# A change to a kernel

A Trainium2 kernel in raw Bass. Each change is traced through the code before it is run; then its result is given, and at the end why.

## The inputs

From the reference program:

~~~python
kernel_name = 'mk_perceiver_d2_seqx_r4_8c0ce6'
~~~

The reference program's inputs, by name, type and shape:

~~~text
x: float32 [2, 256, 256]
ctx_1024: float32 [2, 4096, 256]
mask_1x1xSxS2_ik1: int32 [1, 1, 256, 4096]
L0_xattn_wq: float32 [256, 256]
L0_xattn_wk: float32 [256, 256]
L0_xattn_wv: float32 [256, 256]
L0_xattn_wo: float32 [256, 256]
L0_xattn_rel_bias: float32 [32, 16]
L0_attn_W_in: float32 [256, 1024]
L0_attn_conv_w: float32 [512, 1, 4]
L0_attn_conv_b: float32 [512]
L0_attn_W_x: float32 [512, 33]
L0_attn_A_log: float32 [512, 16]
L0_attn_D_param: float32 [512]
L0_attn_W_out: float32 [512, 256]
L0_ffn_W_r: float32 [256, 256]
L0_ffn_W_k: float32 [256, 256]
L0_ffn_W_v: float32 [256, 256]
L0_ffn_mu_r: float32 [256]
L0_ffn_mu_k: float32 [256]
L1_xattn_Wq: float32 [256, 256]
L1_xattn_bq: float32 [256]
L1_xattn_Wk: float32 [256, 256]
L1_xattn_bk: float32 [256]
L1_xattn_Wv: float32 [256, 256]
L1_xattn_bv: float32 [256]
L1_xattn_Wo: float32 [256, 256]
L1_xattn_bo: float32 [256]
L1_attn_time_decay: float32 [256]
L1_attn_time_first: float32 [256]
L1_attn_key_w: float32 [256, 256]
L1_attn_value_w: float32 [256, 256]
L1_attn_recep_w: float32 [256, 256]
L1_attn_out_w: float32 [256, 256]
L1_ffn_w_gate: float32 [1024, 256]
L1_ffn_w_up: float32 [1024, 256]
L1_ffn_w_down: float32 [256, 1024]
~~~

## The kernel

This version passes the check below. Parts that the changes do not touch are left out, as marked.

~~~python
from contextlib import ExitStack
import numpy as np
import concourse.bass as bass
from concourse import mybir
F32 = mybir.dt.float32
BF16 = mybir.dt.bfloat16
I32 = mybir.dt.int32
ALU = mybir.AluOpType
ACT = mybir.ActivationFunctionType
AX = mybir.AxisListType
B, T, D = 2, 256, 256
S = 4096
H, DH = 16, 16
R = B * T
RT = R // 128
KC = D // 128
CH = 512
NCH = B * S // CH
HG = 4
NG = H // HG
NT = S // 128
QT = NT // 4
VW = DH + 1
ROWS = 6 * DH
KROWS = ROWS + 3
DI = 512
DC = DI // 128
NS = 16
NB = 32
TW = 384
RW = 640
VEC = 640
FI = 1024
FC = FI // 128
MASKED = -1e20
MASKED_BF16 = -(173 / 128) * 2.0 ** 66
PIECES = 16
SUMMED = PIECES + 13
KEEP = SUMMED + 1
KEPT = KEEP + 4
SHOWN = KEPT + 4
LOWEST = -3.0e38
ROUND = 12582912.0
EPS = 1e-5
UNITS = 2 * HG * (S // CH)
STEPS = 2 * NG
UNITS_AT = (((1, 1, 1),) + ((1, 2, 2), (1, 1, 2)) * 6 + ((1, 0, 1), (1, 1, 2), (0, 0, 1)),
            ((1, 2, 1), (1, 2, 1), (1, 2, 1), (1, 2, 2)) * 3 + ((1, 2, 1), (0, 0, 1), (1, 1, 2), (1, 1, 2)))
OWN = 13
ROWS_AT = 14
def total(L, j0, j1):
    return sum(map(sum, UNITS_AT[L][j0:j1]))
LEAD = [total(L, OWN, NT // 2) for L in range(2)]
DONE = [total(L, OWN, ROWS_AT) for L in range(2)]
def units_at(L, k, j, part):
    first = total(L, OWN if j >= OWN else 0, j) + sum(UNITS_AT[L][j][:part])
    first, k = (first, k + 2) if j >= OWN else (first + LEAD[L], k + 1)
    return [(k, first + m) for m in range(UNITS_AT[L][j][part] if k < STEPS else 0)]
def rows_before(L, k):
    return min(UNITS * (k + 1) + DONE[L], UNITS * STEPS)
def bank_turn(L, n):
    return n + max(0, n - DONE[L]) // UNITS
def masked_by_act(k, i):
    return i % 2 == 1 and i % 8 != 1
def masked_upto(k, i):
    return sum(masked_by_act(kk, ii) for kk in range(k + 1) for ii in range(i + 1 if kk == k else NT))
def unit(u):
    q, r = divmod(u, UNITS // 4)
    hh, r = divmod(r, 4)
    tt, c2 = divmod(r, 2)
    return q, hh, tt, 2 * q + c2
def build(nc, A, out):
    ctx = ExitStack()
    with ctx:
        def sb(name, shape, dt):
            return ctx.enter_context(nc.sbuf_tensor(name, shape, dt))
        sems = {}
        def sem(name):
            if name not in sems:
                sems[name] = ctx.enter_context(nc.semaphore(name))
            return sems[name]
        k_dram = [nc.dram_tensor(f"k_parts{L}", (H, 3 * DH, B * S), BF16, kind="Internal").ap() for L in range(2)]
        v_dram = [nc.dram_tensor(f"v_ones{L}", (NG, 128, B * NT * HG * VW), F32, kind="Internal").ap() for L in range(2)]
        q_dram = [nc.dram_tensor(f"q_parts{L}", (3, H * DH, R), BF16, kind="Internal").ap() for L in range(2)]
        keep_dram = nc.dram_tensor("keep_rows", (4, 128), F32, kind="Internal").ap()
        bias_dram = nc.dram_tensor("bias_vectors", (H, 128 + 2 * VEC), F32, kind="Internal").ap()
        x = sb("x", [128, RT, D], F32)
        xn = sb("xn", [128, RT, D], F32)
        xnT = sb("xnT", [128, KC, R], F32)
        wo_pad = sb("wo_pad", [128, NG, D], F32)
        identf = sb("identf", [128, 128], F32)
        identb = sb("identb", [128, 128], BF16)
        lessb = sb("lessb", [128, 128], BF16)
        zsel = sb("zsel", [128, HG], F32)
        onesf = sb("onesf", [128, 128], F32)
        bcself = sb("bcself", [96, 32], F32)
        bcsel = sb("bcsel", [96, 32], BF16)
        stats = sb("stats", [128, RT, 6], F32)
        mv = sb("mv", [128, RT, 2], F32)
        vare = sb("vare", [128, RT], F32)
        nhalf = sb("nhalf", [128, RT], F32)
        rstd = sb("rstd", [128, RT], F32)
        mx = sb("mx", [128, 8, 8], F32)
        mneg = sb("mneg", [128, 8], F32)
        mres = sb("mres", [128, 8], F32)
        mparts = sb("mparts", [128, 3, 8], BF16)
        zr = sb("zr", [128, 64], F32)
        cols = sb("cols", [128, 64], F32)
        fsc = sb("fsc", [128, 48], F32)
        acoef = sb("acoef", [128, DC * NS], F32)
        Kz = [sb(f"Kz{b}", [128, HG, S], BF16) for b in range(B)]
        Tz = sb("Tz", [128, H * 3 * CH], BF16)
        Vz = sb("Vz", [128, B, NT * HG * VW], F32)
        Qz = sb("Qz", [128, H * R], BF16)
        Pz = sb("Pz", [128, 8960], F32)
        OT = sb("OT", [128, NG, R], F32)
        PS = ctx.enter_context(nc.psum_tensor("PS", [128, 8, 512], F32))
        K0, K1 = (Kz[b][:, :, :].rearrange("p h s -> p (h s)").bitcast(F32) for b in range(B))
        Vf = Vz[:, :, :].rearrange("p a b -> p (a b)")
        Qf = Qz[:, :].bitcast(F32)
        OTf = OT[:, :, :].rearrange("p g r -> p (g r)")
        junk = Pz[:, 8192:8960].bitcast(BF16).rearrange("p (a n) -> p a n", a=3)
        def probs(i):
            return Pz[:, 1024 * (i % 4):1024 * (i % 4) + 1024]
        def tile3(zone, o, c, n):
            return zone[:, o:o + c * n].rearrange("p (c n) -> p c n", c=c)
        Tf = Tz[:, 0:4 * S].bitcast(F32)
        ctxf = [tile3(Tf, 1024 * n, KC, CH) for n in range(4)]
        def ctxb(L, i, s):
            return Pz[:, 1024 * s:1024 * s + 1024].rearrange("p (k s) -> p k s", k=KC) if L else ctxf[(2 * i + s) % 4]
        def ctx_sem(L, i, s):
            return (sem(f"kv_ctx{s}"), 16 * (i + NCH // 4 + 1)) if L else (sem(f"kv_ctx{(2 * i + s) % 4}"), 16 * ((2 * i + s) // 4 + 1))
        def kb(s, half, part):
            o = 2048 + 1536 * s + 256 * (3 * half + part)
            return Pz[:, o:o + 256].bitcast(BF16)
        def kres(half):
            return Pz[:, 5120 + 512 * half:5632 + 512 * half]
        def vb(s):
            return Pz[:, 6144 + 1088 * s:6144 + 1088 * s + 1088].rearrange("p (g w) -> p g w", g=NG)
        wk = [tile3(Tf, 4096, KC, D), tile3(K0, 0, KC, D)]
        wv = [tile3(Tf, 4608, KC, D), tile3(K0, 512, KC, D)]
        wq = [tile3(Tf, 5120, KC, D), tile3(Pz, 1536, KC, D)]
        win = tile3(K0, 1536, KC, 2 * DI)
        wx = tile3(K0, 3584, DC, 2 * NS + 1)
        wout = tile3(K0, 3716, DC, D)
        wr = tile3(Pz, 0, KC, D)
        wkey = tile3(Pz, 512, KC, D)
        wval = tile3(Pz, 1024, KC, D)
        relb = Pz[0:NB, 0:H]
        onehot = Pz[0:NB, 64:64 + 2 * VEC]
        bvec = OTf[0:H, 128:128 + 2 * VEC]
        bpad = Tf[0:H, 5632:5632 + 128 + 2 * VEC]
        bias_rows = Tz[:, 4 * S:4 * S + 2 * HG * RW].bitcast(F32).rearrange("p (h n) -> p h n", n=RW)
        bias_cols = Tz[:, 4 * S + 2 * HG * RW:4 * S + 2 * HG * (RW + TW)].bitcast(F32).rearrange("p (h n) -> p h n", n=TW)
        bjunk = Pz[:, 8320:8320 + CH].bitcast(BF16).rearrange("p (a n) -> p a n", a=2)
        qf = [tile3(K1, 0, 2, R), tile3(Pz, 2048, 2, R)]
        qr = [tile3(K1, 1024, 2, R), tile3(Pz, 3072, 2, R)]
        qpart = [[tile3(z, o + 512 * a, 2, R // 2).bitcast(BF16) for a in range(3)] for z, o in ((K1, 2048), (Qf, 2560))]
        bo_row = Pz[:, 8640:8896]
        maskall = Tz[:, 0:4 * S]
        masks = Tz[:, 0:2 * S].rearrange("p (t s) -> p t s", t=2)
        maskTs = Tz[:, 2 * S:4 * S].rearrange("p (i t) -> p i t", i=NT)
        pairs = maskTs.rearrange("p (i two) t -> p i two t", two=2)
        qsel = Tz[:, 22528:22528 + 3 * HG * ROWS].rearrange("p (n r) -> p n r", r=ROWS)
        keepcol = cols[:, 52:54]
        keepcolq = cols[:, 54:56]
        keeprow = Pz[:, 6144:6144 + T]
        keepq = Pz[:, 8192:8192 + T]
        rowsum = Pz[:, 4096:8192].rearrange("p (t s) -> p t s", t=2)
        shown = Pz[:, 4096:8192].bitcast(I32).rearrange("p (i t) -> p i t", t=T)
        gateq = Tz[:, 4 * S:4 * S + KC * FI].rearrange("p (k n) -> p k n", k=KC)
        upq = Tz[:, 4 * S + KC * FI:4 * S + 2 * KC * FI].rearrange("p (k n) -> p k n", k=KC)
        downq = Tz[:, 4 * S + 2 * KC * FI:4 * S + 2 * KC * FI + FC * D].rearrange("p (k n) -> p k n", k=FC)
        maski = [Pz[:, 4096 + 1024 * s:5120 + 1024 * s].bitcast(I32) for s in range(2)]
        XW = T + 3
        xin = K1[:, 0:DC * B * XW].rearrange("p (m b t) -> p m b t", m=DC, b=B)
        xc = tile3(K1, 2072, DC, R)
        uu = tile3(K1, 4120, DC, R)
        dt = K1[:, 6168:6680]
        abar = [PS[:, 2 + m_ % 2, :] for m_ in range(DC)]
        dbx = [tile3(Vf, 2048, DC, R), tile3(K1, 2072, DC, R)]
        res = tile3(Qf, 0, DC, R)
        Bc = [Qf[:, 2048:2560], Qf[:, 2560:3072]]
        tmp = Qf[:, 3072:3584]
        tmp2 = Qf[:, 3584:4096]
        hc = tile3(OTf, 0, DC, R)
        bcp = Tz[0:96, 24064:24576]
        bt32 = Pz[0:32, 8320:8576].bitcast(BF16)
        yg = tile3(K1, 0, DC, R)
        ysum = [PS[:, m_, :] for m_ in range(2)] + \
            [Tz[:, 4 * S + 1024 * m_:4 * S + 1024 * m_ + 1024].bitcast(F32) for m_ in range(2)]
        xr = tile3(Vf, 0, KC, R)
        xk = tile3(Vf, 1024, KC, R)
        rg = tile3(Vf, 2048, RT, D)
        ka = tile3(Qf, 0, KC, R)
        kq = tile3(Qf, 1024, KC, R)
        gated = tile3(Qf, 2048, RT, D)
        CB, CD, CW = 0, 4, 8
        CMR, CMK, CNR, CNK = 24, 26, 28, 30
        CBQ, CBK, CBV = 32, 34, 36
        CTD, CTF, CDP = 40, 42, 44
        def col(c):
            return cols[:, c:c + 1]
        block = ctx.enter_context(nc.Block())
        chain = [0]
        def mark(i_):
            chain[0] += 1
            i_.then_inc(sem("dve_chain"), 1)
        def settle(e):
            e.wait_ge(sem("dve_chain"), chain[0])
        def link(e, i_):
            mark(i_)
            settle(e)
        def kv_load(e, L, i, s):
            e.dma_start(ctxb(L, i, s), A["ctxT"][bass.ds(2 * i + s, 1)].rearrange("o p k s -> (o p) k s"))\
                .then_inc(ctx_sem(L, i, s)[0], 16)
        def kv_load_ahead(e, L, i, s):
            e.wait_ge(sem("kv_vps"), 2 * (2 * i + s + NCH * L + 1))
            kv_load(e, L, i + 1, s)
        def kv_store(e, L, i, s):
            c = 2 * i + s
            for half in range(2):
                e.wait_ge(sem(f"kv_lo{half}"), c + NCH * L + 2)
                for part in range(3):
                    dst = k_dram[L].rearrange("h (a d) s -> h a d s", a=3)[8 * half:8 * half + 8, part, :, bass.ds(c * CH, CH)]
                    e.dma_start(dst, kb(s, half, part)).then_inc(sem(f"kv_kstored{s}"), 16)
            e.wait_ge(sem("kv_vcopied"), 4 * (c + NCH * L) + 6)
            w = 4 * HG * VW
            g0 = 1 - L
            e.dma_start(v_dram[L].rearrange("g p w -> p g w")[:, g0:NG, bass.ds(c * w, w)], vb(s)[:, g0:NG, :])\
                .then_inc(sem(f"kv_vstored{s}"), 16)
        def kv_pe(e, L, i, s, between=None):
            c = 2 * i + s + NCH * L
            e.wait_ge(*ctx_sem(L, i, s))
            for half in range(2):
                e.wait_ge(sem(f"kv_lo{half}" if L else f"kv_res{half}"), c + 1)
                for k in range(KC):
                    m = e.matmul(PS[:, 4 + half, :], wk[L][:, k, half * 128:half * 128 + 128], ctxb(L, i, s)[:, k, :],
                                 start=(k == 0), stop=(k == KC - 1))
                m.then_inc(sem(f"kv_kps{half}"), 1)
                if between:
                    between(2 * half)
                e.wait_ge(sem("kv_vcopied"), 4 * c + 2 * half + 2)
                for st in range(2):
                    t = 2 * half + st
                    for k in range(KC):
                        m = e.matmul(PS[:, 6, st * D:st * D + D], ctxb(L, i, s)[:, k, t * 128:t * 128 + 128], wv[L][:, k, :],
                                     start=(k == 0), stop=(k == KC - 1))
                m.then_inc(sem("kv_vps"), 1)
                if between:
                    between(2 * half + 1)
        def kv_value_tile(s, half, st):
            t = 2 * half + st
            to = vb(s).rearrange("p g (t h w) -> p g t h w", t=4, w=VW)[:, :, t, :, 0:DH]
            return to, PS[:, 6, st * D:st * D + D].rearrange("p (g h d) -> p g h d", g=NG, d=DH)
        def kv_own_values(c, half, st):
            b, t = divmod(4 * c + 2 * half + st, NT)
            return Vz[:, b, t * HG * VW:(t + 1) * HG * VW].rearrange("p (h w) -> p h w", w=VW)[:, :, 0:DH]
        def kv_act_hi(e, L, i, s, half):
            c = 2 * i + s + NCH * L
            if half == 0:
                e.wait_ge(sem(f"kv_kstored{s}"), 96 * (i + NCH // 2 * L + 1))
            e.wait_ge(sem(f"kv_kps{half}"), c + 1)
            e.activation(kb(s, half, 0), PS[:, 4 + half, :], ACT.Identity,
                         bias=col(CBK + half) if L else 0.0).then_inc(sem(f"kv_hi{half}"), 1)
# ... lines 266 to 280 left out
        def kv_act_mid(e, i, s, half):
            c = 2 * i + s
            e.wait_ge(sem(f"kv_res{half}"), c + 2)
            e.activation(kb(s, half, 1), kres(half), ACT.Identity).then_inc(sem(f"kv_mid{half}"), 1)
        def kv_pe_less(e, i, s, half, part):
            e.wait_ge(sem(f"kv_{('hi', 'mid')[part]}{half}"), 2 * i + s + NCH + 1)
            e.matmul(PS[:, 4 + half, :], lessb[:, :], kb(s, half, part), start=False, stop=(part == 1),
                     skip_group_check=True).then_inc(sem(f"kv_res{half}"), 1)
        def kv_act_rest(e, i, s, half, part):
            e.wait_ge(sem(f"kv_res{half}"), 2 * (2 * i + s) + NCH + 1 + part)
            e.activation(kb(s, half, part), PS[:, 4 + half, :], ACT.Identity, bias=col(CBK + half))\
                .then_inc(sem(f"kv_{('hi', 'mid', 'lo')[part]}{half}"), 1)
# ... lines 293 to 303 left out
        def kv_dve(e, i, s, between=None):
            c = 2 * i + s
            for half in range(2):
                if between and half == 0:
                    between(0)
                e.wait_ge(sem(f"kv_hi{half}"), c + 1)
# ... lines 310 to 316 left out
        def kv_pool(e, i, s):
            c = 2 * i + s
            for half in range(2):
                e.wait_ge(sem(f"kv_mid{half}"), c + 1)
                e.tensor_tensor(kb(s, half, 2), kres(half), kb(s, half, 1), ALU.subtract)\
                    .then_inc(sem(f"kv_lo{half}"), 1)
        def kv_begin(e, L):
            for s in range(2):
                v = vb(s).rearrange("p g (t w) -> p g t w", w=VW)
                for g in range(NG):
                    e.memset(v[:, g, :, DH:VW], 1.0).then_inc(sem("kv_ones"), 1)
            if L == 0:
                e.memset(Vf.rearrange("p (t w) -> p t w", w=VW)[:, :, DH:VW], 1.0).then_inc(sem("kv_ones"), 1)
            e.wait_ge(sem("kv_ones"), 2 * NG * (L + 1) + 1)
        def kv_credits(e):
            for half in range(2):
                e.sem_inc(sem(f"kv_res{half}"), 1)
                e.sem_inc(sem(f"kv_lo{half}"), 1)
            e.sem_inc(sem("kv_vcopied"), 2)
            for s in range(2):
                e.sem_inc(sem(f"kv_kstored{s}"), 96)
                e.sem_inc(sem(f"kv_vstored{s}"), 16)
# ... lines 339 to 357 left out
        def ln_pool(e, k):
            for h in range(2):
                e.wait_ge(sem("ln_var"), 2 * k + h + 1)
                e.tensor_tensor(rstd[:, 2 * h:2 * h + 2], vare[:, 2 * h:2 * h + 2], nhalf[:, 2 * h:2 * h + 2], ALU.pow)\
                    .then_inc(sem("ln_rstd"), 1)
        def keep_busy(e, n, bank=6):
            for _ in range(n):
                e.matmul(PS[:, bank, :].rearrange("p (a n) -> p a n", n=128), identb[:, :],
                         identb[:, :].unsqueeze(1).broadcast_to([128, 4, 128]), start=True, stop=True,
                         skip_group_check=True)
        def ln_pe(e, k):
            for r in range(RT):
                e.wait_ge(sem("ln_norm"), RT * k + r + 1)
                for c in range(KC):
                    m = e.transpose(PS[:, c, r * 128:r * 128 + 128], xn[:, r, c * 128:c * 128 + 128], identf[:, :])
                    if r == RT - 1:
                        m.then_inc(sem("ln_tps"), 1)
            if k:
                keep_busy(e, 5)
        def ln_act(e, k):
            e.wait_ge(sem("ln_tps"), 2 * k + 1)
            e.activation(xnT[:, 0, :], PS[:, 0, :], ACT.Identity).then_inc(sem("ln_T"), 1)
        def q_pe(e, L, k):
            e.wait_ge(sem("ln_T"), 2 * (k + 1))
            e.wait_ge(sem(f"ld_wq{L}"), 16)
            for half in range(2):
                for c in range(KC):
                    m = e.matmul(PS[:, 2 + half, :], wq[L][:, c, half * 128:half * 128 + 128], xnT[:, c, :],
                                 start=(c == 0), stop=(c == KC - 1))
                m.then_inc(sem("q_ps"), 1)
        def q_dve_first(e):
            for half in range(2):
                e.wait_ge(sem("q_ps"), half + 1)
                mark(e.tensor_copy(qf[0][:, half, :], PS[:, 2 + half, :]))
            settle(e)
            e.tensor_copy(qpart[0][0], qf[0]).then_inc(sem("q_part"), 1)
            e.wait_ge(sem("q_part"), 1)
            link(e, e.tensor_tensor(qr[0], qf[0], qpart[0][0], ALU.subtract))
            e.tensor_copy(qpart[0][1], qr[0]).then_inc(sem("q_part"), 1)
            e.wait_ge(sem("q_part"), 2)
            e.tensor_tensor(qpart[0][2], qr[0], qpart[0][1], ALU.subtract).then_inc(sem("q_part"), 1)
        def q_dve_scaled(e, half):
            e.wait_ge(sem("q_ps"), 2 + half + 1)
            mark(e.scalar_tensor_tensor(out=qf[1][:, half, :].rearrange("p (b t) -> p b t", b=B),
                                        in0=PS[:, 2 + half, :].rearrange("p (b t) -> p b t", b=B),
                                        scalar=col(CBQ + half), in1=keepq.unsqueeze(1).broadcast_to([128, B, T]),
                                        op0=ALU.add, op1=ALU.mult))
        def q_dve_parts(e, half):
            f, r = qf[1][:, half, :], qr[1][:, half, :]
            p = [qpart[1][a][:, half, :] for a in range(3)]
            n = 3 + 3 * half
            settle(e)
            e.tensor_copy(p[0], f).then_inc(sem("q_part"), 1)
            e.wait_ge(sem("q_part"), n + 1)
            link(e, e.tensor_tensor(r, f, p[0], ALU.subtract))
            e.tensor_copy(p[1], r).then_inc(sem("q_part"), 1)
            e.wait_ge(sem("q_part"), n + 2)
            e.tensor_tensor(p[2], r, p[1], ALU.subtract).then_inc(sem("q_part"), 1)
        QBANK = (0, 1, 2, 0)
        def q_pool_tables(e):
            e.memset(qsel, 0.0).then_inc(sem("c_pool"), 1)
            e.wait_ge(sem("c_pool"), 4)
            own = identb[:, 0:HG * DH].rearrange("p (h d) -> p h d", d=DH).unsqueeze(2)
            for part, (r0, n) in enumerate(((0, 3), (3, 2), (5, 1))):
                to = qsel.rearrange("p (h a) (r d) -> p h a r d", a=3, d=DH)[:, :, part, r0:r0 + n, :]
                e.tensor_copy(to, own.broadcast_to([128, HG, n, DH])).then_inc(sem("c_pool"), 1)
        def q_pe_place(e, hh):
            if hh == 0:
                e.wait_ge(sem("c_pool"), 7)
            if hh == 3:
                e.wait_ge(sem("q_loaded0"), 6 * 16 + 24)
            for part in range(3):
                e.wait_ge(sem("q_part"), 3 + part + 1)
                m = e.matmul(PS[0:ROWS, QBANK[hh], :], qsel[:, 3 * hh + part, :], qpart[1][part][:, 0, :],
                             start=(part == 0), stop=(part == 2))
            m.then_inc(sem("q_ps"), 1)
        def q_act_place(e):
            for hh in range(HG):
                e.wait_ge(sem("q_ps"), 4 + hh + 1)
                e.activation(Qz[0:ROWS, hh * R:hh * R + R], PS[0:ROWS, QBANK[hh], :], ACT.Identity)\
                    .then_inc(sem("q_loaded0"), 24)
        def q_store_first(e):
            for part in range(3):
                e.wait_ge(sem("q_part"), part + 1)
                e.dma_start(q_dram[0][part].rearrange("(h p) r -> p h r", h=2), qpart[0][part])\
                    .then_inc(sem("q_stored"), 16)
        def q_store_half(e, half):
            for part in range(3):
                e.wait_ge(sem("q_part"), 3 + 3 * half + part + 1)
                e.dma_start(q_dram[1][part].rearrange("(h p) r -> h p r", h=2)[half], qpart[1][part][:, half, :])\
                    .then_inc(sem("q_stored"), 16)
        def q_load(e, L, g):
            e.wait_ge(sem("q_stored"), 3 * 16 * (2 + g // 2 if L else 1))
            for rows, part in enumerate([0, 0, 0, 1, 1, 2]):
                to = Qz[DH * rows:DH * rows + DH, HG * R * g:HG * R * g + HG * R].rearrange("p (h r) -> p h r", h=HG)
                of = q_dram[L][part, HG * DH * g:HG * DH * g + HG * DH, :].rearrange("(h d) r -> d h r", d=DH)
                e.dma_start(to, of).then_inc(sem(f"q_loaded{g}"), 16)
        UBANK = (4, 5, 7)
        def at_group(g, scale, more=0):
            return g[0] * scale + (g[1] * scale + more)
        def at_step(L, g, b, scale, more=0):
            return at_group(g, 2 * scale, (2 * NG * L + b) * scale + more)
        def at_load_keys(e, L, g, b, q):
            w = S // 4
            for rows in (3 * DH, 2 * DH, DH):
                r0 = {3: 0, 2: 3, 1: 5}[rows // DH] * DH
                src = k_dram[L][bass.ds(at_group(g, HG), HG), 0:rows, b * S + q * w:b * S + q * w + w]
                e.dma_start(Kz[b][r0:r0 + rows, :, q * w:q * w + w], src.rearrange("h r s -> r h s"))\
                    .then_inc(sem(f"at_k{b}{q}"), 16)
        def at_load_values(e, L, g, b, q):
            w = QT * HG * VW
            o = b * NT * HG * VW + q * w
            src = v_dram[L][bass.ds(at_group(g, 1), 1), :, o:o + w].rearrange("g p w -> (g p) w")
            e.dma_start(Vz[:, b, q * w:q * w + w], src).then_inc(sem(f"at_v{b}{q}"), 16)
        def at_load(e, L, g, b, also=None):
            for q in range(4):
                e.wait_ge(sem("at_pv"), at_step(L, g, b, NT, QT * (q + 1) + 4 - 2 * NT))
                at_load_keys(e, L, g, b, q)
                at_load_values(e, L, g, b, q)
                if also:
                    also(q)
        def unit_bank(L, k, u):
            return UBANK[bank_turn(L, UNITS * k + u) % 3]
        def rows_bank(L, k):
            return UBANK[(rows_before(L, k) + k) % 3]
        def at_count(L, k, scale, more=0):
            return (STEPS * L + k) * scale + more
        def at_pe_unit(e, L, k, u, bank=None):
            g, b = divmod(k, 2)
            q, hh, tt, c = unit(u)
            if u % (UNITS // 4) == 0:
                e.wait_ge(sem(f"at_k{b}{q}"), 48 * (NG * L + g + 1))
            if L == 1 and k == 0:
                if u < UNITS // 4 and u % 4 == 0:
                    e.wait_ge(sem("q_loaded0"), 6 * 16 + 24 * (u // 4 + 1))
            elif b == 0 and u == 0:
                e.wait_ge(sem(f"q_loaded{g}"), 6 * 16 * (L + 1))
            n = UNITS * k + u
            since = (n - DONE[L]) % UNITS if n >= UNITS + DONE[L] else UNITS
            if since == 2:
                e.wait_ge(sem("at_qrows"), at_count(L, k - 1, 2, 2))
            else:
                e.wait_ge(sem("at_seen"), at_count(L, k, UNITS, u + 1 + (since < 2)))
            o = (HG * g + hh) * R + b * T + tt * 128
            e.matmul(PS[:, unit_bank(L, k, u) if bank is None else bank, :], Qz[0:ROWS, o:o + 128],
                     Kz[b][0:ROWS, hh, c * CH:c * CH + CH], start=True, stop=True).then_inc(sem("at_unit"), 1)
        def at_pe_rows(e, L, k):
            e.wait_ge(sem("at_mparts"), at_count(L, k, 1, 1))
            e.wait_ge(sem("at_seen"), at_count(L, 0, UNITS, rows_before(L, k) + 1))
            for hh in range(HG):
                p0 = 96 - 32 * (hh // 2)
                for tt in range(2):
                    o = (hh % 2) * T + tt * 128
                    m = e.matmul(PS[p0:p0 + 3, rows_bank(L, k), o:o + 128], mparts[:, :, 2 * hh + tt], identb[:, :],
                                 start=True, stop=True)
            m.then_inc(sem("at_rows"), 1)
        def at_pe_scores(e, L, k, i):
            g, b = divmod(k, 2)
            if i == 0:
                e.wait_ge(sem("at_qrows"), at_count(L, k, 2, 2))
            e.wait_ge(sem("at_exp"), at_count(L, k, NT, i + 1))
            for hh in range(HG):
                bank = 2 * (i % 2) + hh // 2
                o = (hh % 2) * T
                if L == 1 and hh % 2 == 0 and i % 2 and not masked_by_act(k, i):
                    e.matmul(PS[:, bank, :].rearrange("p (h t) -> p h t", h=2), identb[:, :],
                             maskTs[:, i:i + 1, :].broadcast_to([128, 2, T]), start=True, stop=False,
                             skip_group_check=True)
                elif hh == 0 and L == 1 and i % 2:
                    e.wait_ge(sem("at_masked"), masked_upto(k, i))
                q = (HG * g + hh) * R + b * T
                m = e.matmul(PS[:, bank, o:o + T], Kz[b][0:KROWS, hh, i * 128:i * 128 + 128], Qz[0:KROWS, q:q + T],
                             start=(L == 0 or i % 2 == 0), stop=True, skip_group_check=True)
            m.then_inc(sem("at_scores"), 1)
        def at_pe_values(e, L, k, i):
            g, b = divmod(k, 2)
            if i == 0:
                e.wait_ge(sem("at_ocopied"), at_count(L, k, 1, 2))
            if i % QT == 0:
                if L == g == 0:
                    e.wait_ge(sem("kv_vcopied"), 4 * NCH + 2)
                else:
                    e.wait_ge(sem(f"at_v{b}{i // QT}"), 16 * (NG * L + g))
            if L == 1 and i % 2 == 0:
                e.wait_ge(sem("at_capped"), at_count(0, k, NT // 2, i // 2 + 1))
            else:
                e.wait_ge(sem("at_exp"), at_count(L, k, NT, i + 3))
            for hh in range(HG):
                o = (i * HG + hh) * VW
                m = e.matmul(PS[32 * hh:32 * hh + VW, 6, 0:T], Vz[:, b, o:o + VW],
                             probs(i)[:, hh * T:hh * T + T], start=(i == 0), stop=(i == NT - 1),
                             skip_group_check=True)
            m.then_inc(sem("at_pv"), 1)
        def at_pe_units(e, L, k, j, part):
            for kk, u in units_at(L, k, j, part):
                at_pe_unit(e, L, kk, u)
        def at_pe_step(e, L, k):
            for j in range(NT // 2):
                if j == ROWS_AT and k + 1 < STEPS:
                    at_pe_rows(e, L, k + 1)
                for part in range(2):
                    at_pe_units(e, L, k, j, part)
                    if j < NT // 2 - 1:
                        at_pe_scores(e, L, k, 2 * j + 2 + part)
                    elif k + 1 < STEPS:
                        at_pe_scores(e, L, k + 1, part)
                if k == STEPS - 1:
                    fin_pe_early(e, L, j)
                for part in range(2):
                    at_pe_values(e, L, k, 2 * j + part)
                at_pe_units(e, L, k, j, 2)
        def at_dve_unit(e, L, k, u, bank=None):
            g, b = divmod(k, 2)
            q, hh, tt, c = unit(u)
            ps = PS[:, unit_bank(L, k, u) if bank is None else bank, :]
            if L == 0 and b == 0 and u == 0:
                e.wait_ge(sem("bias_rows"), 16 * (g + 1))
            e.wait_ge(sem("at_unit"), at_count(L, k, UNITS, u + 1))
            to = mx[:, 2 * hh + tt, c:c + 1]
            if L == 0 and c == 0:
                o = RW - CH - 128 * (1 - tt)
                e.sem_inc(sem("at_turn"), 1)
                e.tensor_tensor_reduce(bjunk[:, u // 2 % 2, :], ps, bias_rows[:, hh, o:o + CH][:, ::-1], 1.0, LOWEST,
                                       ALU.add, ALU.max, to).then_inc(sem("at_seen"), 1)
            elif L == 0:
                e.tensor_reduce(to, ps, AX.X, ALU.max).then_inc(sem("at_seen"), 1)
            else:
                e.sem_inc(sem("at_turn"), 1)
                e.tensor_tensor_reduce(junk[:, u % 3, :], ps, masks[:, tt, c * CH:c * CH + CH], 1.0, LOWEST,
                                       ALU.add, ALU.max, to).then_inc(sem("at_seen"), 1)
        def at_dve_bias(e, k, i):
            if k % 2 == 0 and i == 0:
                e.wait_ge(sem("bias_cols"), 16 * (k // 2 + 1))
            t0 = 128 if i == 2 else 0
            o = TW // 3 * i
            e.wait_ge(sem("at_scores"), at_count(0, k, NT, i + 1))
            for half in range(2):
                ps = PS[:, 2 * (i % 2) + half, :].rearrange("p (h t) -> p h t", t=T)[:, :, t0:T]
                e.tensor_tensor(ps, ps, bias_cols[:, 2 * half:2 * half + 2, o:o + T - t0][:, :, ::-1], ALU.add)\
                    .then_inc(sem("at_biased"), 1)
        def at_dve_units(e, L, k, j, part):
            for kk, u in units_at(L, k, j, part):
                at_dve_unit(e, L, kk, u)
        def at_dve_step(e, L, k):
            for j in range(NT // 2):
                if j == OWN and k + 1 < STEPS:
                    at_dve_top(e, L, k + 1)
                for part in range(2):
                    at_dve_units(e, L, k, j, part)
                    if L == 0 and j == 0 and part == 0:
                        at_dve_bias(e, k, 2)
                    if L == 0 and j == NT // 2 - 1 and k + 1 < STEPS:
                        at_dve_bias(e, k + 1, part)
                at_dve_units(e, L, k, j, 2)
        def at_dve_top(e, L, k):
            e.wait_ge(sem("at_seen"), at_count(L, k, UNITS, UNITS + 3))
            e.tensor_reduce(mneg[:, :], mx[:, :, :], AX.X, ALU.max, negate=True).then_inc(sem("at_top"), 1)
            e.wait_ge(sem("at_top"), at_count(L, k, 4, 1))
            e.tensor_reduce(mparts[:, 0, :], mneg[:, :].unsqueeze(2), AX.X, ALU.max).then_inc(sem("at_top"), 1)
            e.wait_ge(sem("at_top"), at_count(L, k, 4, 2))
            e.tensor_tensor(mres[:, :], mneg[:, :], mparts[:, 0, :], ALU.subtract).then_inc(sem("at_top"), 1)
            e.wait_ge(sem("at_top"), at_count(L, k, 4, 3))
            e.tensor_reduce(mparts[:, 1, :], mres[:, :].unsqueeze(2), AX.X, ALU.max).then_inc(sem("at_top"), 1)
            e.wait_ge(sem("at_top"), at_count(L, k, 4, 4))
            e.tensor_tensor(mparts[:, 2, :], mres[:, :], mparts[:, 1, :], ALU.subtract)\
                .then_inc(sem("at_mparts"), 1)
        def at_act_rows(e, L, k):
            g, b = divmod(k, 2)
            e.wait_ge(sem("at_rows"), at_count(L, k, 1, 1))
            for m_ in range(2):
                p0 = 96 - 32 * m_
                o = (HG * g + 2 * m_) * R
                to = Qz[96:99, o:o + 2 * R].rearrange("p (h r) -> p h r", h=2)
                e.activation(to[:, :, b * T:b * T + T], PS[p0:p0 + 3, rows_bank(L, k), :].rearrange("p (h t) -> p h t", h=2),
                             ACT.Identity).then_inc(sem("at_qrows"), 1)
        def at_act_out(e, L, k):
            g, b = divmod(k, 2)
            e.wait_ge(sem("at_pv"), at_count(L, k, NT, NT + 4))
            if L == 1:
                e.wait_ge(sem("wq_done"), 1)
            e.activation(OT[:, g, b * T:b * T + T], PS[:, 6, 0:T], ACT.Identity).then_inc(sem("at_ocopied"), 1)
        def at_act_step(e, L, k):
            for i in range(NT):
                if i == NT - 2 and k + 1 < STEPS:
                    at_act_rows(e, L, k + 1)
                e.wait_ge(sem("at_scores"), at_count(L, k, NT, i + 1))
                e.wait_ge(sem("at_pv"), at_count(L, k, NT, i + 1))
                if i == 2 and k == 0:
                    for s in range(2):
                        e.wait_ge(sem(f"kv_kstored{s}"), 96 * (NCH // 2 * (L + 1) + 1))
                        e.wait_ge(sem(f"kv_vstored{s}"), 16 * (NCH // 2 * (L + 1) + 1))
                if L == 0 and i < 3:
                    for half in range(2):
                        e.wait_ge(sem("at_biased"), at_count(0, k, 6, 2 * i + half + 1))
                        m = e.activation(probs(i)[:, half * 512:half * 512 + 512], PS[:, 2 * (i % 2) + half, :], ACT.Exp)
                else:
                    m = e.activation(probs(i), PS[:, 2 * (i % 2):2 * (i % 2) + 2, :].rearrange("p a n -> p (a n)"), ACT.Exp)
                m.then_inc(sem("at_exp"), 1)
                if L == 1 and i + 2 < NT and masked_by_act(k, i + 2):
                    e.wait_ge(sem("at_exp"), at_count(L, k, NT, i + 3))
                    e.activation(PS[:, 2:4, :].rearrange("p a (h t) -> p (a h) t", h=2),
                                 maskTs[:, i + 2:i + 3, :].broadcast_to([128, HG, T]), ACT.Identity)\
                        .then_inc(sem("at_masked"), 1)
                if i == 1 and k:
                    at_act_out(e, L, k - 1)
                if i == 8 and L == 1 and k == STEPS - 1:
                    tm_act_decay(e)
        def at_pool(e):
            e.wait_ge(sem("mask_done"), SHOWN)
            for k in range(STEPS):
                for i in range(0, NT, 2):
                    e.wait_ge(sem("at_exp"), at_count(1, k, NT, i + 3))
                    to = probs(i).bitcast(I32).rearrange("p (h t) -> p h t", h=HG)
                    e.tensor_tensor(to, to, shown[:, i // 2:i // 2 + 1, :].broadcast_to([128, HG, T]), ALU.mult)\
                        .then_inc(sem("at_capped"), 1)
        def at_begin(e):
            e.sem_inc(sem("at_seen"), 3)
            e.sem_inc(sem("at_exp"), 2)
            e.sem_inc(sem("at_pv"), 4)
            e.sem_inc(sem("at_ocopied"), 2)
        def bias_table(g, more, width):
            of = bias_dram[bass.ds(at_group(g, HG), HG)]
            return bass.AP(of.tensor, of.offset + more, [[1, 128], [128 + 2 * VEC, HG], [1, width]])
        def bias_load_rows(e, g, first=False):
            if not first:
                e.wait_ge(sem("at_seen"), at_step(0, (g[0], g[1] - 1), 1, UNITS, UNITS // 4 + 3))
            e.dma_start(bias_rows, bias_table(g, 0, RW)).then_inc(sem("bias_rows"), 16)
        def bias_load_cols(e, g, first=False):
            if not first:
                e.wait_ge(sem("at_biased"), at_step(0, (g[0], g[1] - 1), 1, 6, 6))
            e.dma_start(bias_cols, bias_table(g, 128 + VEC + 1, TW)).then_inc(sem("bias_cols"), 16)
        def at_load_all(e):
            with e.Fori(1, NG) as g:
                at_load(e, 1, (g, 0), 0)
                at_load(e, 1, (g, 0), 1)
        def at_load_all_and_masks(e):
            for g in range(1, NG):
                def masks_of(b):
                    return (lambda q: mask_load(e, 8 * (g - 1) + 4 * b + q)) if g < 3 else None
                bias_load_rows(e, (0, g))
                at_load(e, 0, (0, g), 0, masks_of(0))
                bias_load_cols(e, (0, g))
                at_load(e, 0, (0, g), 1, masks_of(1))
        WQ_AT = 12
        def at_pe(e, L):
            if L == 1:
                for u in range(UNITS):
                    at_pe_unit(e, L, 0, u)
                    if u in (3, 7):
                        q_pe_place(e, 2 + u // 4)
                    if u == WQ_AT:
                        for j in range(3):
                            wq_pe(e, j)
            for u in range(DONE[L]):
                at_pe_unit(e, L, 1, u)
            at_pe_rows(e, L, 0)
            e.wait_ge(sem("at_ones"), B * HG * (L + 1))
            for u in range(DONE[L], DONE[L] + 2):
                at_pe_unit(e, L, 1, u)
            for i in range(2):
                at_pe_scores(e, L, 0, i)
            for u in range(DONE[L] + 2, LEAD[L]):
                at_pe_unit(e, L, 1, u)
            for k in range(STEPS):
                at_pe_step(e, L, k)
        def at_dve(e, L):
            if L == 1:
                for u in range(UNITS):
                    at_dve_unit(e, L, 0, u)
                    if u == WQ_AT:
                        for j in range(3):
                            wq_dve(e, j)
            at_dve_top(e, L, 0)
            if L == 1:
                q_dve_parts(e, 1)
            for u in range(DONE[L] + 2):
                at_dve_unit(e, L, 1, u)
            if L == 0:
                for i in range(2):
                    at_dve_bias(e, 0, i)
            for u in range(DONE[L] + 2, LEAD[L]):
                at_dve_unit(e, L, 1, u)
            for k in range(STEPS):
                at_dve_step(e, L, k)
        EARLY = (0, 1, 2)
        def early_units(do, e, i, s, cuts):
            def between(place):
                for k in range(*cuts[place:place + 2]):
                    u = UNITS // 4 * (i - 4) + 8 * s + k
                    do(e, 0, 0, u, EARLY[u % 3])
            return between
        def at_act_ones(e, b, hh):
            e.activation(Kz[b][ROWS:KROWS, hh, :], onesf[ROWS:KROWS, 0:1].broadcast_to([3, S]), ACT.Identity)\
                .then_inc(sem("at_ones"), 1)
        def at_pool_ones(e, b, hh):
            e.memset(Kz[b][ROWS:KROWS, hh, :], 1.0).then_inc(sem("at_ones"), 1)
        def at_act(e, L):
            if L == 1:
                e.wait_ge(sem("rows_proj"), PROJ["ssm"] + RT)
                e.wait_ge(sem("mask_done"), KEPT)
                for hh in range(HG):
                    for b in range(B):
                        at_act_ones(e, b, hh)
                shown_act(e)
                table_of(e, ACT.Exp)
            at_act_rows(e, L, 0)
            for k in range(STEPS):
                at_act_step(e, L, k)
            at_act_out(e, L, STEPS - 1)
        FIN_PARTS = [(g, 0, R) for g in range(NG - 1)] + [(NG - 1, 0, T), (NG - 1, T, R)]
        FIN_ROWS = [(g, r) for g in range(NG) for r in range(RT) if (g, r) < (NG - 1, RT // 2)]
        zwide = Tz[:, 22528:22528 + 2 * R].bitcast(F32)
        def fin_pe_sums(e, L, n):
            g, lo, hi = FIN_PARTS[n]
            e.wait_ge(sem("at_ocopied"), at_count(L, 2 * g + 2 * hi // R, 1, 2))
            e.wait_ge(sem("fin_o"), len(FIN_PARTS) * L + n)
            for r in range((hi - lo) // 128):
                m = e.matmul(PS[:, 7, r * HG:r * HG + HG], OT[:, g, lo + r * 128:lo + r * 128 + 128], zsel[:, :],
                             start=True, stop=True)
            m.then_inc(sem("fin_z"), 1)
        def fin_pe_spread(e, L, n):
            g, lo, hi = FIN_PARTS[n]
            e.wait_ge(sem("fin_zwide"), len(FIN_PARTS) * L + n + 1)
            for r in range((hi - lo) // 128):
                m = e.matmul(PS[:, 7, r * 128:r * 128 + 128], zwide[:, r * 128:r * 128 + 128], identf[:, :],
                             start=True, stop=True)
            m.then_inc(sem("fin_zb"), 1)
        def fin_pe_rows(e, L, g, r):
            e.wait_ge(sem("fin_o"), len(FIN_PARTS) * L + g + 1 + (g == NG - 1 and r >= RT // 2))
            m = e.matmul(PS[:, 4 + r // 2, (r % 2) * D:(r % 2) * D + D], OT[:, g, r * 128:r * 128 + 128],
                         wo_pad[:, g, :], start=(g == 0 and r % 2 == 0), stop=(g == NG - 1), skip_group_check=True)
            if g == NG - 1:
                m.then_inc(sem("fin_proj"), 1)
        def fin_pe_early(e, L, j):
            if j == 1:
                if L == 1:
                    e.wait_ge(sem("tm_exponents"), 1)
                e.wait_ge(sem("ld_small"), 16 * 7)
                e.wait_ge(sem(f"ld_wo{L}"), 64)
            if 1 <= j < 9:
                (fin_pe_sums, fin_pe_spread)[(j - 1) % 2](e, L, (j - 1) // 2)
            if 5 <= j:
                for g, r in FIN_ROWS[2 * (j - 5):2 * (j - 5) + 2]:
                    fin_pe_rows(e, L, g, r)
        def fin_pe(e, L):
            fin_pe_sums(e, L, 4)
            keep_busy(e, 3)
            fin_pe_spread(e, L, 4)
            keep_busy(e, 4)
            for r in range(RT // 2, RT):
                fin_pe_rows(e, L, NG - 1, r)
            keep_busy(e, 8)
# ... lines 810 to 820 left out
        def fin_dve_early(e, L):
            if L == 1:
                tm_dve_exponents(e)
            for n in range(4):
                fin_dve_part(e, L, n)
        def fin_dve_add(e, L, rr):
            e.wait_ge(sem("fin_proj"), RT * L + 2 * rr + 2)
            xx = x[:, 2 * rr:2 * rr + 2, :]
            mark(e.tensor_tensor(xx, xx, PS[:, 4 + rr, :].rearrange("p (r d) -> p r d", r=2), ALU.add))
        def fin_dve(e, L):
            fin_dve_add(e, L, 0)
            fin_dve_part(e, L, 4)
            settle(e)
            ln_half(e, 1 + 3 * L, 0)
            fin_dve_add(e, L, 1)
            settle(e)
            ln_half(e, 1 + 3 * L, 1)
        PROJ = {"ssm": 0, "mix": RT, "tm": 2 * RT}
        def proj_pe(e, lhs, w, n, ready, count):
            for m_ in range(n):
                e.wait_ge(sem(ready), count + m_ + 1)
                for r in range(RT):
                    m = e.matmul(PS[:, 2 + r // 2, (r % 2) * D:(r % 2) * D + D], lhs(m_, r), w[:, m_, :],
                                 start=(m_ == 0 and r % 2 == 0), stop=(m_ == n - 1), skip_group_check=True)
                    if m_ == n - 1:
                        m.then_inc(sem("rows_proj"), 1)
        def proj_dve(e, name, k):
            for rr in range(RT // 2):
                e.wait_ge(sem("rows_proj"), PROJ[name] + 2 * rr + 2)
                xx = x[:, 2 * rr:2 * rr + 2, :]
                link(e, e.tensor_tensor(xx, xx, PS[:, 2 + rr, :].rearrange("p (r d) -> p r d", r=2), ALU.add))
                ln_half(e, k, rr)
        def ssm_slots(e, slot):
            slot(0, 0, first=True)
            slot(0, 1)
            with e.Fori(1, NS // 2 - 1) as i:
                slot(i, 0)
                slot(i, 1)
            slot(NS // 2 - 1, 0)
            slot(NS // 2 - 1, 1, more=False)
        def ssm_pe(e):
# ... lines 862 to 883 left out
            def spread_b(n):
                e.wait_ge(sem("ssm_hc"), 4 * n + 4)
                e.wait_ge(sem("ssm_bcopied"), n + 1)
                e.matmul(PS[:, 7, :], bcsel[0:96, bass.ds(n, 1)].broadcast_to([96, 128]), bcp,
                         start=True, stop=True).then_inc(sem("ssm_b"), 1)
            def spread_c(n, more):
                e.wait_ge(sem("ssm_hc"), 4 * n + 8)
                if more:
                    e.wait_ge(sem("ssm_bcopied"), n + 3)
                e.matmul(PS[:, 7, :], bcsel[0:96, bass.ds(n + NS, 1)].broadcast_to([96, 128]), bcp,
                         start=True, stop=True).then_inc(sem("ssm_c"), 1)
            def slot(i, s, first=False, more=True):
# ... lines 896 to 898 left out
                def between(place):
                    if place == 0 and not first:
                        kv_pe_less(e, *((i, 0) if s else (i - 1, 1)), 1, 1)
                    if place == 1:
# ... lines 903 to 916 left out
        def table_of(e, f):
            e.activation(fsc[:, 47:48], onesf[:, 0:1], f)
# ... lines 919 to 942 left out
            def copy_b(n, s):
                e.wait_ge(sem("ssm_b"), n + 1)
                e.wait_ge(sem("ssm_bfree"), 4 * (n + 1))
                e.activation(Bc[s], PS[:, 7, :], ACT.Identity).then_inc(sem("ssm_bcopied"), 1)
            def decays(n, ms):
                for m_ in ms:
                    e.wait_ge(sem("ssm_scan"), 4 * n + m_ + 1)
                    e.activation(v3(abar[m_])[:, :, 1:T], v3(dt)[:, :, 1:T], ACT.Exp,
                                 scale=acoef[:, bass.ds(n * DC + m_, 1)]).then_inc(sem("ssm_abar"), 1)
# ... lines 952 to 980 left out
            def inputs(n, s):
                for m_ in range(DC):
                    e.wait_ge(sem("ssm_bcopied"), n + 2)
                    e.wait_ge(sem("ssm_hc"), 4 * n + m_ + 1)
                    e.tensor_tensor(dbx[s][:, m_, :], uu[:, m_, :], Bc[s], ALU.mult).then_inc(sem("ssm_bfree"), 1)
            def slot(i, s, first=False, more=True):
                if more:
                    inputs(2 * i + s + 1, 1 - s)
                for m_ in range(2, DC):
                    e.wait_ge(sem("ssm_hc"), 4 * (2 * i + s) + m_ + 9)
                    e.tensor_tensor(ysum[m_], ysum[m_], hc[:, m_, :], ALU.add).then_inc(sem(f"ssm_hfree{m_}"), 1)
# ... lines 992 to 1030 left out
            def scans(n, s):
                for m_ in range(DC):
                    e.wait_ge(sem("ssm_abar"), 4 * n + m_ + 1)
                    e.wait_ge(sem("ssm_bfree"), 4 * (n + 2) + m_ + 1)
                    e.tensor_tensor_scan(dbx[s][:, m_, :], abar[m_], dbx[s][:, m_, :], 0.0, ALU.mult, ALU.add)\
                        .then_inc(sem("ssm_scan"), 1)
            def outputs(n, s):
                for m_ in range(DC):
                    e.wait_ge(sem("ssm_scan"), 4 * n + m_ + 3)
                    e.wait_ge(sem("ssm_c"), n + 1)
                    e.wait_ge(sem(f"ssm_hfree{m_}"), n + 1)
                    e.tensor_tensor(hc[:, m_, :], dbx[s][:, m_, :], PS[:, 7, :], ALU.mult).then_inc(sem("ssm_hc"), 1)
# ... lines 1043 to 1055 left out
        def mask_load(e, p):
            if p >= 2:
                e.wait_ge(sem("mask_done"), p - 1)
            e.dma_start(maski[p % 2], A["mask_pieces"][p]).then_inc(sem(f"mask_ld{p % 2}"), 16)
# ... lines 1060 to 1085 left out
        def shown_act(e):
            e.wait_ge(sem("wq_done"), 3)
            for h in range(4):
                e.activation(shown[:, 4 * h:4 * h + 4, :], pairs[:, 4 * h:4 * h + 4, 0, :], ACT.Identity,
                             scale=-1.0 / MASKED_BF16, bias=1.0).then_inc(sem("mask_done"), 1)
        def mask_keep(e):
            e.wait_ge(sem("mask_done"), KEEP)
            e.wait_ge(sem("mask_done"), KEEP + 1)
            for t in range(4):
                e.dma_start(keep_dram[t].unsqueeze(1), cols[:, 52 + t:53 + t]).then_inc(sem("keep_moved"), 16)
            e.wait_ge(sem("keep_moved"), 64)
            e.dma_start(keeprow, keep_spread(0)).then_inc(sem("keep_moved"), 16)
        def keep_spread(t):
            return bass.AP(keep_dram.tensor, keep_dram.offset + 128 * t, [[0, 128], [1, T]])
# ... lines 1100 to 1153 left out
        AW = T + 1
# ... lines 1155 to 1167 left out
        def fb(t):
            return t.unsqueeze(1).broadcast_to([128, B, T])
        def v3(t):
            return t.rearrange("p (b t) -> p b t", b=B)
        def tm_dve_exponents(e):
            def step(i_):
                link(e, i_)
# ... lines 1175 to 1186 left out
            def step(i_):
                link(e, i_)
# ... lines 1189 to 1198 left out
        def tm_act_decay(e):
            e.wait_ge(sem("tm_exponents"), 1)
            for t, of in zip((e1, e2, e1b, e2b), xe):
                e.activation(t.rearrange("p c t -> p (c t)"), of.rearrange("p c t -> p (c t)"), ACT.Exp).then_inc(sem("tm_factors"), 1)
# ... lines 1203 to 1214 left out
        def tm_act(e):
            for m_ in range(2):
                e.wait_ge(sem("tm_r"), m_ + 1)
                e.activation(rs[:, m_, :], PS[:, 4 + m_, :], ACT.Sigmoid).then_inc(sem("tm_rs"), 1)
        def tm_dve(e):
            link(e, e.memset(aa[:, :, :, 0:1], 0.0))
            def did(i_):
                mark(i_)
                return chain[0]
            def needs(n):
                e.wait_ge(sem("dve_chain"), n)
# ... lines 1226 to 1231 left out
            def scan(c, b):
                needs(made[c])
                return did(e.tensor_tensor_scan(aa[:, c, b, 1:AW], e1b[:, c, :], d1[:, c, b * T:b * T + T], 0.0,
                                                ALU.mult, ALU.add))
            def weigh(c, n):
                needs(n)
                return did(e.tensor_tensor(v3(t1[:, c, :]), aa[:, c, :, 0:T], fb(e1[:, c, :]), ALU.mult))
            def with_own(c, n):
                needs(n)
                return did(e.tensor_tensor(t1[:, c, :], t1[:, c, :], t2[:, c, :], ALU.add))
            def received(c, n):
                needs(n)
                e.wait_ge(sem("tm_rs"), c + 1)
                e.tensor_tensor(t1[:, c, :], t1[:, c, :], rs[:, c, :], ALU.mult).then_inc(sem("tm_w"), 1)
# ... lines 1246 to 1257 left out
        WQ = [("w_down", downq), ("w_gate", gateq), ("w_up", upq)]
        wsum, wmean, wscale = fsc[:, 0:3], fsc[:, 3:6], fsc[:, 6:9]
        def wq_load(e, j):
            e.dma_start(wst[j], A[WQ[j][0]]).then_inc(sem(f"wq_ld{j}"), 16)
        def wq_act(e):
            for j in range(3):
                e.wait_ge(sem(f"wq_ld{j}"), 16)
                to = WQ[j][1].rearrange("p k n -> p (k n)")
                e.activation(to, wst[j], ACT.Abs, accum_out=wsum[:, j:j + 1]).then_inc(sem("wq_sum"), 1)
# ... lines 1267 to 1276 left out
        def wq_pe(e, j):
            e.wait_ge(sem("wq_sum"), j + 1)
            e.wait_ge(sem("kv_vcopied"), 8 * NCH + 2)
            e.wait_ge(sem("c_pool"), 3)
            e.matmul(PS[:, 6, 256 + j:257 + j], onesf[:, :], wsum[:, j:j + 1], start=True, stop=True)\
                .then_inc(sem("wq_ps"), 1)
        def wq_dve(e, j):
            e.wait_ge(sem("wq_ps"), 3)
            e.tensor_scalar(wmean[:, j:j + 1], PS[:, 6, 256 + j:257 + j], 1.0 / (D * FI), EPS, ALU.mult, ALU.max)\
                .then_inc(sem("dve_chain"), 1)
            chain[0] += 1
            settle(e)
            e.reciprocal(wscale[:, j:j + 1], wmean[:, j:j + 1]).then_inc(sem("wq_scale"), 1)
# ... lines 1290 to 1301 left out
            def step(i_):
                link(e, i_)
            def scales(v, am, rs_, iv):
                step(e.tensor_reduce(am, v, AX.X, ALU.max, apply_absolute_value=True))
                step(e.tensor_scalar(am, am, EPS, None, ALU.max))
                step(e.reciprocal(rs_, am))
                step(e.tensor_scalar(rs_, rs_, 127.0, None, ALU.mult))
# ... lines 1309 to 1323 left out
            def product(r):
                s = r % 2
                e.wait_ge(sem("ff_up"), r + 1)
                e.wait_ge(sem("ff_silu"), r + 1)
                e.scalar_tensor_tensor(out=hf[r], in0=PS[:, 4 * s + 2:4 * s + 4, :].rearrange("p a n -> p (a n)"),
                                       scalar=usc[:, r:r + 1], in1=hf[r], op0=ALU.mult, op1=ALU.mult)\
                    .then_inc(sem("ff_h"), 1)
# ... lines 1331 to 1351 left out
        def ff_dve_out(e, r):
            s = r % 2
            e.wait_ge(sem("ff_down"), r + 1)
            e.scalar_tensor_tensor(out=y[:, r, :], in0=PS[:, 4 * s + 1, 0:D], scalar=dsc[:, r:r + 1], in1=x[:, r, :],
                                   op0=ALU.mult, op1=ALU.add).then_inc(sem("ff_y"), 1)
# ... lines 1357 to 1406 left out
            def hidden(r):
                e.wait_ge(sem("ff_clip"), r + 3)
                if r >= 2:
                    e.wait_ge(sem("ff_htps"), r - 1)
                e.activation(hq[r % 2], ha, ACT.Identity, bias=minus_round).then_inc(sem("ff_quant"), 1)
            e.wait_ge(sem("ff_scales"), 1)
            def silu(r):
                s = r % 2
                e.wait_ge(sem("ff_gate"), r + 1)
                e.activation(hf[r], PS[:, 4 * s:4 * s + 2, :].rearrange("p a n -> p (a n)"), ACT.Silu,
                             scale=gsc[:, r:r + 1]).then_inc(sem("ff_silu"), 1)
# ... lines 1418 to 1700 left out
def kernel(**inputs):
# ... lines 1702 to 1706 left out
    def halves(w, n):
        return w.reshape(n, 128, -1).transpose(1, 0, 2)
    def column(v, n):
        return v.reshape(n, 128).T
    def padded_bv(v):
        o = _np.zeros((4, 32, NG), _np.float32)
        o[:, 0:DH, :] = v.reshape(NG, HG, DH).transpose(1, 2, 0)
        return o.reshape(128, NG)
    def heads(w):
        return w.reshape(NG, HG, DH, D).transpose(1, 2, 0, 3)
# ... lines 1717 to 1731 left out
    arrays = {
# ... lines 1733 to 1739 left out
        "bcsel": _np.tile(_np.eye(32, dtype=_np.float32), (3, 1)),
# ... lines 1741 to 1757 left out
    for name, v in arrays.items():
        v = _np.ascontiguousarray(v)
        given[f"in_{name}"] = v
        aps[name] = nc.dram_tensor(f"in_{name}", v.shape, _mybir.dt.from_np(v.dtype), kind="ExternalInput").ap()
    out = nc.dram_tensor("out_rows", (RT, 128, D), _mybir.dt.float32, kind="ExternalOutput").ap()
# ... lines 1763 to 1767 left out
~~~

## The check

Each version is built for the chip and then run in the instruction-level simulator with its race detector on. The run must end, and the outputs must be finite and agree with the reference within bounds. A version can fail by a data race, a semaphore race, a deadlock, NaN or inf, wrong values, a read of memory that it has not written, or a refusal by the build. The simulator fills memory that was never written with NaN and refuses most reads of bytes that still belong to an earlier tile.

## Change 1, to the kernel above

~~~diff
--- before.py
+++ after.py
@@ -61,7 +61,7 @@
 def bank_turn(L, n):
     return n + max(0, n - DONE[L]) // UNITS
 def masked_by_act(k, i):
-    return i % 2 == 1 and i % 8 != 1
+    return i % 2 == 1 and i != 1
 def masked_upto(k, i):
     return sum(masked_by_act(kk, ii) for kk in range(k + 1) for ii in range(i + 1 if kk == k else NT))
 def unit(u):
@@ -561,11 +561,11 @@
                         at_pe_scores(e, L, k, 2 * j + 2 + part)
                     elif k + 1 < STEPS:
                         at_pe_scores(e, L, k + 1, part)
+                at_pe_units(e, L, k, j, 2)
                 if k == STEPS - 1:
                     fin_pe_early(e, L, j)
                 for part in range(2):
                     at_pe_values(e, L, k, 2 * j + part)
-                at_pe_units(e, L, k, j, 2)
         def at_dve_unit(e, L, k, u, bank=None):
             g, b = divmod(k, 2)
             q, hh, tt, c = unit(u)
~~~

### Trace

1. The diff, in order.
 - Hunk 1, `masked_by_act`: tiles i = 9, 17, 25 join the set that ScalarE seeds. This touches layer 1 only, PSUM banks 2 and 3, `maskTs`, `at_masked` and `masked_upto`.
 - Hunk 2, `at_pe_step`: the part-2 `at_pe_units` call moves ahead of `fin_pe_early` and the two `at_pe_values`. This touches the TensorE order of `at_unit` against `at_pv`, banks 4, 5, 7 and 6.

2. Hunk 1, counts. ScalarE seeds when `i + 2 < NT and masked_by_act(k, i + 2)`, so i = 1, 3, ..., 29 seed 3, 5, ..., 31: 15 per step. `masked_upto(0, 9)` is 4 (3, 5, 7, 9), and the fourth seed comes after exp 7. `masked_upto(1, 3)` is 16. Both sides use one function, and it names no tile below 2, which ScalarE's `i + 2` cannot reach, so the counts match.

3. Does a seed overwrite scores still being read? It waits `at_exp` >= i+3; with the credit of 2 that means exp(i) has completed. The next scores in banks 2 and 3 are tile i+2, which wait for `at_exp` i+3 and then `at_masked`. Scores i+1 go to banks 0 and 1. No collision arises.

4. Does a matmul with `start=False` add to the seed? The Trainium skill's PSUM page says ScalarE writes leave the written bits alone, and accumulation happens only where a bit is set. Tile 1 is still unmasked by ScalarE: `identb` with `start=True` covers all 512 columns of each bank on 128 partitions, setting every bit. Scores 1, 3, 5, 7 run with `start=False` and clear nothing. Tile 9 lost its own clear, but finds the bits of tile 1. Nothing printed within the step puts a `start=True` write in banks 2 or 3: units use 4, 5, 7, values use 6, even tiles use 0 and 1. Each k repeats tile 1.

5. Are the added operands legal and written? The `maskTs[:, i+2:i+3, :]` broadcast is the form already used for tile 3, from the same buffer, fp32 into PSUM. Mask values are bf16 either way, so the identity product and the copy give equal numbers.

6. Hunk 2, unit order. Units keep their mutual order: parts 0, 1, 2 of j, then j+1. `at_pe_rows` at j = 14 still follows part 2 of j = 13. So `bank_turn` and `rows_before` still match. At k = 7, `units_at` gives k = 8 or 9 and range(0), so nothing new stands near `fin_pe_early` in banks 4, 5, 7.

7. Can a unit now wait for values behind it? Ordinary units wait for `at_seen`, from VectorE. VectorE's waits are `at_unit`, its own tops, the bias tables and, in layer 0, `at_scores`. At j = 15 its biases need scores (k+1, 0) and (k+1, 1), both ahead of part 2. At j = 0 it needs scores 2, also ahead.

8. The sharp case is `since == 2`, which waits for `at_qrows`. In layer 0, j = 14 is (1, 1, 2), so since 0 and 1 are parts 0 and 1, and since 2 heads part 2, now before values 28 and 29. The wait needs `at_act_rows(k+1)`, at ScalarE's i = 30, before its waits for that tile. Reaching it takes exp 29: `at_pv` 30 less credit 4 is 26 tiles, values 0 to 25, issued by j = 12; scores 29 are issued at j = 13. Rows are issued at the head of j = 14. No cycle. In layer 1, j = 14 is also (1, 1, 2) and `DONE` is 1, giving the same place; Pool's caps need only exps.

9. Scores against values: scores 2j+3 need exp 2j+1, which needs values through 2j-3, two trips back. At a step's edge, scores (k, 3) need exp (k, 1), needing values 29 of the previous step, from j = 14. `at_act_out` waits for all 32 values; the part-2 units ahead of values 30 and 31 do not need it.

10. Key loads: `at_load` for step k+2, quarter 0, waits for 8 value tiles of step k, issued by j = 3; its units begin at j = 13. `LEAD` is 7 and 9, below 16, so only quarter 0 is touched. Quarter 3 of step k+1 needs values 31 of step k-1, complete before those units. Bias rows for step 2g need `at_seen` of step 2g-1's first 16 units, seen in step 2g-2 before j = 13.

11. Did a reader rely on `at_seen` or `at_unit` implying values? `bias_load_rows` guards `bias_rows`, which only VectorE reads; `at_pv` now follows more units, so waits on it cover more. The left-out parts of `tm_dve_exponents`, `ssm_act` and `mask_pool` cannot be checked here.

12. Weighing: no fault was met. The riskiest new access is the seed for tile 9 followed by scores with `start=False`, closed by tile 1's full-bank `start=True` and the `at_masked` wait. The riskiest order is the `at_qrows` unit ahead of values 28, closed by step 8. The forecast is that the check is met.

Verdict before the run: it passes the check (chance of passing: 91 in 100).

### Result

The version passed the check.

## Why change 1 passed

A near version deadlocked:

~~~text
DeadlockException: Deadlock detected!
simulate(): machine quiescent with 51 timeline(s) still parked — deadlock:
  core 0 I-13754: parked on SemWait { wait: SyncWait { sync_type: semaphore, id: 216, ant_name: Some("at_masked"), wait_mode: sem_ge_imm, wait_value: Some(1), wait_reg: None }, receive_overhead_ns: 29 }
  core 0 I-1378
~~~

From that version to this one:

~~~diff
--- before.py
+++ after.py
@@ -62,5 +62,5 @@
     return n + max(0, n - DONE[L]) // UNITS
 def masked_by_act(k, i):
-    return i % 2 == 1
+    return i % 2 == 1 and i != 1
 def masked_upto(k, i):
     return sum(masked_by_act(kk, ii) for kk in range(k + 1) for ii in range(i + 1 if kk == k else NT))
~~~

The easiest break is tile 1, the first odd score tile of each step in layer 1. ScalarE seeds only tile `i + 2`, under `if L == 1 and i + 2 < NT and masked_by_act(k, i + 2)`, so its first seed is tile 3, issued after the exp of tile 1. Tile 1 must take its mask from TensorE's `identb` matmul with `start=True`, and `i != 1` keeps it there. That matmul also sets the written bits of banks 2 and 3, so later seeds are added to by scores with `start=False`.

Seeds and demands then agree: tiles 3, 5, ..., 31, 15 per step, and `masked_upto(0, 3)` is 1.

In the near version `i % 2 == 1` includes tile 1. TensorE takes `e.wait_ge(sem("at_masked"), masked_upto(k, i))` with value 1 before scores (0, 1). The first increment of `at_masked` needs exp(0, 1), which needs those scores. The message shows a wait on `at_masked` for value 1. Its printed part gives no engine, so the pairing with TensorE's tile 1 is read from the code.

The deciding rule, that a semaphore wait must not precede, on the same engine, the work that the increment it needs depends on, comes from the code and the message. The written-bit rule comes from the Trainium skill's page on PSUM.

The trace in hindsight. The forecast was right. Steps 2 and 4 decided it: step 2 lists the seeds as 3, 5, ..., 31, 15 per step, and step 4 keeps tile 1 on the `identb` matmul that sets every bit. Recounting gives `masked_upto(0, 9)` = 4, `masked_upto(1, 3)` = 16, `LEAD` 7 and 9, and `at_pv` 30 less 4 = 26 tiles in step 8. The trace did not spell out the cycle that tile 1 would cause if it were counted as seeded. Step 11 left the unprinted parts of `tm_dve_exponents`, `ssm_act` and `mask_pool` open; the pass settles that doubt for the simulator, not for a chip.

To carry over. When a shared predicate moves tiles from one engine's mask path to another, list the tiles that the producer loop can reach and check that the waiting loop demands no other, above all the first tile. Check also that a matmul, such as the full-bank `start=True` one here, still sets the PSUM written bits where the seed goes, and that nothing clears them again before the accumulate onto an engine-written seed.
